# A change to a kernel

A Trainium2 kernel in raw Bass. Each change is traced through the code before it is run; then its result is given, and at the end why.

## The inputs

From the reference program:

~~~python
kernel_name = 'mk_conv_attn_hybrid_d2_conv_nchw128_r2_6cfd5d'
~~~

The reference program's inputs, by name, type and shape:

~~~text
x: float32 [2, 64, 32, 32]
L0_conv_Wq: float32 [64, 64]
L0_conv_bq: float32 [64]
L0_conv_Wk: float32 [64, 64]
L0_conv_bk: float32 [64]
L0_conv_Wv: float32 [64, 64]
L0_conv_bv: float32 [64]
L0_conv_Wo: float32 [64, 64]
L0_conv_bo: float32 [64]
L0_conv_gn_w: float32 [64]
L0_conv_gn_b: float32 [64]
L1_attn_v_matrix: float32 [4, 8, 1, 64, 64]
L1_attn_q_matrix: float32 [4, 8, 1, 64, 64]
L1_ffn_router_w: float32 [64, 8]
L1_ffn_router_b: float32 [8]
L1_ffn_expert_w: float32 [8, 64, 64]
L1_ffn_expert_b: float32 [8, 64]
~~~

## The kernel

This version passes the check below. Parts that the changes do not touch are left out, as marked.

~~~python
from contextlib import ExitStack
from concourse import mybir
ALU = mybir.AluOpType
ACT = mybir.ActivationFunctionType
AX_X = mybir.AxisListType.X
AX_XY = mybir.AxisListType.XY
AX_XYZ = mybir.AxisListType.XYZ
F32 = mybir.dt.float32
F32R = mybir.dt.float32r
BF16 = mybir.dt.bfloat16
U32 = mybir.dt.uint32
P = 128
B = 2
C = 64
# ... lines 15 to 17 left out
NH = 512
HALVES = N // NH
TT = N // P
QB = 256
QT = QB // P
# ... lines 23 to 27 left out
LAYERS = 4
NHEAD = 8
E = 8
# ... lines 31 to 69 left out
PV_BANK = 7
P_RING = 8
IN_REST = 10
IN_GATES = 12
PROJ_BANKS = (1, 3, 2)
CEN_BANKS = (0, 2, 4, 5)
# ... lines 76 to 84 stand in the diff
BY_POOL = [i for i in range(B, len(MOE) - B) if i % 3 == 2]
BY_DVE = [i for i in range(len(MOE)) if i not in BY_POOL]
SCALED = 6
def conv_attn_hybrid_kernel(nc, x, wqk, sel, wv, wo, cols, bv_row, vt, q_pairs, router, expw, expb, rb_row, consts, cbf, ones, out):
    with ExitStack() as ctx:
        def sb(name, shape, dt=F32):
            return ctx.enter_context(nc.sbuf_tensor(name, shape, dt))
# ... lines 92 to 94 left out
        psum = ctx.enter_context(nc.psum_tensor("psum", [P, 8, 512], F32))
# ... lines 96 to 107 left out
        vt_sb = sb("vt_sb", [P, LAYERS, 2, NHEAD // 2 * C])
        q_pair = sb("q_pair", [P, LAYERS, NHEAD // 2, C])
        rw_sb = sb("rw_sb", [P, B * E])
        expw_sb = sb("expw_sb", [P, E // 2, C])
        expb_sb = sb("expb_sb", [P, P])
        rb_sb = sb("rb_sb", [P, E])
# ... lines 114 to 116 left out
        weight_sb = sb("weight_sb", [P, E])
        cbf_sb = sb("cbf_sb", [P, 1 + E // 2, P], BF16)
# ... lines 119 to 136 left out
        o_sb = sb("o_sb", [P, 2, QB])
# ... lines 138 to 144 left out
        scaled = spare_q[:, 5 * N:5 * N + SCALED * NH].rearrange("p (i n) -> p i n", n=NH)
        spare = probs[:].rearrange("p u j n -> p (u j n)").rearrange("p (a n) -> p a n", n=N)
        t1, z_t, t2 = (spare[:, i, :] for i in range(1, 4))
# ... lines 148 to 151 left out
        bn = sb("bn", [P, N // QB, 6])
# ... lines 153 to 160 left out
        gram = sb("gram", [P, C])
        gv = sb("gv", [P, B, NHEAD // 2, C])
# ... lines 163 to 165 left out
        tt_f = sb("tt_f", [P, C])
        cen_rw = sb("cen_rw", [P, P + B * E])
        lg = sb("lg", [P, TT * B, E])
        lg2 = sb("lg2", [P, TT * B, E])
        m1 = sb("m1", [P, TT * B])
        m2 = sb("m2", [P, TT * B])
        cand = sb("cand", [P, TT * B, E])
        pick = sb("pick", [P, TT * B])
        hot1 = sb("hot1", [P, TT * B, E])
        hot2 = sb("hot2", [P, TT * B, E])
        dlt = sb("dlt", [P, TT * B])
# ... lines 177 to 182 stand in the diff
        expb_part = sb("expb_part", [P, 3, P], BF16)
        expb_rest = sb("expb_rest", [P, P])
        names = (
            "warm w_rep_zero in_x0 in_x1 in_w in_cols in_eye in_wqk1 in_v in_c in_bv idle_ready eye_rep_ready tops_zero marks_ready w_rep_ready  fill_ready padded in_fill "
            "eps_ready attn_t_by_act share_ready halves_zero in_gates maxima_done small_full rep_cols_ready rep_full rep_act rep_dve rep_pool first_row_in ident_r_ready v_out parts0 parts0_in parts1 in_rest zeroed_v v_ready qk_full v_full "
            "slot_full slot_free st_full st_done rden_ready normed late_rows_full late_row_in late_t_full late_normed last_full last_normed attn_t_full attn_t_copied pv_done o_copied out_written pool_chain max_split "
# ... lines 189 to 195 stand in the diff
        mrow_in = [sem(f"mrow_in{i}") for i in range(2)]
        parts_out = [sem(f"parts_out{b}") for b in range(B)]
        def max_jobs(g):
            start = LEAD + TOGETHER * (g + sum(e < g for e in CATCH_UP))
            return [v for v in range(start, start + TOGETHER * (1 + (g in CATCH_UP))) if v < UNITS]
        def max_of(v):
# ... lines 202 to 263 left out
        def _(sp):
# ... lines 265 to 272 left out
            def ones_rows(b):
                sp.wait_ge(S["fill_ready"], 1)
                sp.wait_ge(S["padded"], 2 * (b + 1))
                slots = slice(1, PP) if b == 0 else slice(PP, B * PP)
                for i in range(2):
                    at = HEAD_AT * i + TOP_ROW
                    sp.dma_start(kop[at:at + SPLIT, slots, :].rearrange("p a (c n) -> p (a c) n", n=NH).bitcast(F32),
                                 fill[:, 0:1, :].broadcast_to([SPLIT, HALVES * (slots.stop - slots.start), NH])
# ... lines 281 to 285 left out
            def operands(slot):
# ... lines 287 to 289 left out
                for i in range(2):
                    q, k = 2 * pp + i, H + 2 * pp + i
                    for op, v, at, first, size in ((qop, q, 0, 0, 2 * DH), (kop, k, 0, 0, 2 * DH),
# ... lines 293 to 295 left out
                        sp.dma_start(op[to:to + size, slot, :].bitcast(F32),
                                     rows[first:first + size, v, :]).then_inc(ops_in[slot], 16)
# ... lines 298 to 323 left out
            for at, source in ((weight_sb[:], consts[:, 6 * P:6 * P + E]), (cen_rw[:, 0:P], consts[:, P:2 * P]),
                               (rw_sb[:], router), (wo_sb[:], wo), (expw_sb[:], expw),
                               (rb_sb[:], rb_row),
                               (eye2_sb[:], consts[:, 6 * P + E:])):
                sp.dma_start(at, source).then_inc(S["in_rest"], 16)
            max_rows(8)
            sp.dma_start(vt_sb[:], vt).then_inc(S["in_rest"], 16)
# ... lines 331 to 333 left out
            for b in range(B):
                for part_ in range(3):
                    to, at = b * HALF_ROWS + part_ * E, (part_ * B + b) * E
                    sp.dma_start(expb_sb[to:to + E, :], expb[at:at + E, :]).then_inc(S["in_gates"], 16)
                    sp.dma_start(select[to:to + E, :, :],
# ... lines 339 to 347 left out
        def _(pe):
# ... lines 349 to 369 left out
            def half_queries_and_keys(hf, c):
                return nc.tensor.matmul(psum[:, 4 + hf, c * QB:(c + 1) * QB], wqk_sb[:, 0, :],
                                        x_sb[:, hf * NH + c * QB:hf * NH + (c + 1) * QB], start=True, stop=True,
                                        skip_group_check=True)
# ... lines 374 to 510 left out
            def project(i):
# ... lines 512 to 520 left out
                nc.tensor.matmul(psum[:, PROJ_BANKS[i], 0:(end - first) * P], wo_sb[:],
                                 attn_t[:, first * P:end * P], start=True, stop=True,
                                 skip_group_check=True).then_inc(S["proj_full"], 1)
# ... lines 524 to 543 left out
            for g in range(FIRST_WIDE):
# ... lines 545 to 564 left out
                for hf, v in enumerate(jobs[2:]):
# ... lines 566 to 568 left out
                    for c in range(HALVES):
                        if g:
                            fill(PV_BANK, QB, False)
# ... lines 572 to 612 left out
            nc.tensor.matmul(psum[:, 6, 0:B * E], centre, rw_sb[:], start=True, stop=True).then_inc(S["crw_full"], 1)
            def column(bank, left, right, start, stop):
                return nc.tensor.matmul(psum[:, bank, 0:1], left, right, start=start, stop=stop, skip_group_check=True)
            def subtract_mean(i):
                first, end = PIECES[i]
                n = (end - first) * P
                nc.tensor.matmul(psum[:, PROJ_BANKS[i], 0:n], ident, neg_mean[:].broadcast_to([P, n]),
                                 start=False, stop=True, skip_group_check=True).then_inc(S["centred"], 1)
# ... lines 621 to 633 left out
            for n, i in enumerate(LN1_ORDER):
                pe.wait_ge(S["t1_ready"], n + 1)
                for t in range(QUARTER):
                    last = nc.tensor.matmul(psum[:, CEN_BANKS[i], t * P:(t + 1) * P],
                                            t1[:, (QUARTER * i + t) * P:(QUARTER * i + t + 1) * P], centre,
                                            start=True, stop=True, skip_group_check=True)
                last.then_inc(S["cen1_full"], 1)
            keep_warm(22, PV_BANK)
            def image(b):
                return slice(b * C, (b + 1) * C)
            for t in range(TT):
                pe.wait_ge(S["z_ready"], t // QUARTER + 1)
                for b in range(B):
                    last = nc.tensor.matmul(psum[image(b), 6, 0:C], z[:, t, image(b)], z[:, t, image(b)],
                                            start=t == 0, stop=t == TT - 1, skip_group_check=True)
            last.then_inc(S["gram0_full"], 1)
            def tokens_to_channels(c):
                for t in range(4 * c, 4 * c + 4):
                    last = nc.tensor.transpose(psum[:, PROJ_BANKS[c], (t % 4) * P:(t % 4 + 1) * P], z[:, t, :], ident)
                last.then_inc(S["zt_full"], 1)
            def by_image(bank, left, right):
                for b in range(B):
                    last = nc.tensor.matmul(psum[image(b), bank, 0:C], left[image(b), :], right[image(b), :],
                                            start=True, stop=True, skip_group_check=True)
                return last
            for l in range(LAYERS):
# ... lines 660 to 671 stand in the diff
                        if k % 2 == 0:
                            pe.wait_ge(S[("gv_act", "gv_dve")[b]], 2 * l + k // 2 + 1)
                        last = nc.tensor.matmul(psum[image(b), 4, 0:C], q_pair[:, l, k, :], gv[:, b, k, :],
                                                start=False, stop=k == NHEAD // 2 - 1, skip_group_check=True)
                last.then_inc(S["m_full"], 1)
                pe.wait_ge(S["w_ready"], l + 1)
                if l < LAYERS - 1:
                    by_image(6, gram, w_l).then_inc(S["u_full"], 1)
                    by_image(7, w_l, tt_l if l else eye2_sb).then_inc(S["tt_full"], 1)
                    pe.wait_ge(S["u_ready"], l + 1)
                    by_image(5, w_l, u_l).then_inc(S["gram_full"], 1)
                    if l < 2:
                        tokens_to_channels(l)
                else:
# ... lines 686 to 699 stand in the diff
                last.then_inc(S["cen2_full"], 1)
            keep_warm(44, YT_BANKS[3])
            for c in range(2):
                if c:
                    keep_warm(10, YT_BANKS[3])
                pe.wait_ge(S["y_ready"], TT * B // 2 * (c + 1))
                for b in range(B):
                    for t in range(4 * c, 4 * c + 4):
                        last = nc.tensor.transpose(psum[:, YT_BANKS[2 * c + b], (t % 4) * P:(t % 4 + 1) * P],
                                                   y[:, t, b, :, :], ident)
# ... lines 710 to 728 stand in the diff
                if r in BY_DVE:
                    pe.wait_ge(S["scaled_dve"], BY_DVE.index(r) + 1)
                elif r >= 0:
                    pe.wait_ge(S["gb_copied"], BY_POOL.index(r) + 1)
            def gates_over_rows(i):
                c, b, k = MOE[i]
                rows = slice(b * HALF_ROWS, (b + 1) * HALF_ROWS)
                nc.tensor.matmul(psum[:, GB_BANKS[i % len(GB_BANKS)], :], select[rows, k, :],
                                 gate_t[rows, c * NH:(c + 1) * NH], start=True, stop=True).then_inc(S["gb_full"], 1)
            def expert_bias(c):
                for s in range(3):
                    nc.tensor.matmul(psum[:, MOE_BANKS[c], :], expb_part[:, s, :],
                                     gate_t[:, c * NH:(c + 1) * NH], start=s == 0, stop=False,
                                     skip_group_check=True)
            def experts(first):
                pair = range(first, first + B)
                for r in pair:
                    if r in BY_DVE:
                        pe.wait_ge(S["scaled_dve"], BY_DVE.index(r) + 1)
                    else:
                        pe.wait_ge(S["scaled_pool"], BY_POOL.index(r) + 1)
                for r in pair:
                    c, b, k = MOE[r]
                    nc.tensor.matmul(psum[b * C:(b + 1) * C, MOE_BANKS[c], :], expw_sb[:, k, :],
                                     scaled[:, r % SCALED, :], start=False, stop=k == E // 2 - 1,
                                     skip_group_check=True).then_inc(S["moe_done"], 1)
            def broadcasts(first, end):
                for i in range(first, end):
                    gate_bank_free(i)
                for i in range(first, end):
# ... lines 759 to 770 stand in the diff
            pool.wait_ge(S["pool_chain"], 1)
            nc.gpsimd.memset(v_aug[:, 0:TT // 2, :, :, :], 0.0).then_inc(S["pool_chain"], 1)
            pool.wait_ge(S["in_eye"], 16)
            for w in range(2):
                for i in range(2):
                    nc.gpsimd.tensor_copy(
                        eye_rep[:, w, HEAD_AT * i:HEAD_AT * i + TOP_ROW].rearrange("p (r d) -> p r d", d=DH),
                        ident.rearrange("p (o d v) -> p o d v", o=1, d=DH)[:, :, :, w * H + i]
                        .broadcast_to([P, COMBOS, DH])).then_inc(S["eye_rep_ready"], 1)
# ... lines 780 to 786 left out
            def pad(b):
                slots = slice(1, PP) if b == 0 else slice(PP, B * PP)
# ... lines 789 to 792 left out
            for hf in range(HALVES):
                at = slice(hf * NH, (hf + 1) * NH)
                pool.wait_ge(S["parts0_in"], 2 * (hf + 1))
                nc.gpsimd.tensor_tensor(part[1][:, 0, at].bitcast(F32R), rest[:, 0, at], part[0][:, 0, at],
                                        ALU.subtract).then_inc(S["parts0"], 1)
            pool.wait_ge(S["rep_act"], len(CHUNKS) + 1)
            nc.gpsimd.tensor_tensor(qop[:, 0, NH:], rep_q1[:], rep_part[:, BY_POOL_CHUNK, :], ALU.add).then_inc(S["rep_pool"], 1)
            chain = [3]
            def link(ins):
                chain[0] += 1
                ins.then_inc(S["pool_chain"], 1)
                pool.wait_ge(S["pool_chain"], chain[0])
            split_done = {}
            def split(first, parts, rest_, last_inc):
                link(nc.gpsimd.tensor_copy(parts[0], first))
                link(nc.gpsimd.tensor_tensor(rest_, first, parts[0], ALU.subtract))
                link(nc.gpsimd.tensor_copy(parts[1], rest_))
                nc.gpsimd.tensor_tensor(parts[2], rest_, parts[1], ALU.subtract).then_inc(S[last_inc], 1)
                split_done[last_inc] = split_done.get(last_inc, 0) + 1
                pool.wait_ge(S[last_inc], split_done[last_inc])
            def normalize(blk):
# ... lines 814 to 816 left out
                nc.gpsimd.tensor_tensor(dst.rearrange("p t (h d) -> p t h d", h=2),
                                        o_tok[:, blk % TOKEN_RING, :, 0:DH].rearrange("p (t h) d -> p t h d", h=2),
                                        rden[:, blk % TOKEN_RING, :, :].rearrange("p t (h o) -> p t h o", o=1)
                                        .broadcast_to([P, HT, 2, DH]), ALU.mult).then_inc(S["normed"], 1)
            for blk in range(len(BLOCKS)):
# ... lines 822 to 826 left out
                if blk < DIRECT or blk == LAST:
# ... lines 828 to 832 left out
                    link(nc.gpsimd.tensor_copy(top, value))
                    nc.gpsimd.tensor_tensor(wide[:, :, :, TOP_ROW + 1:TOP_ROW + 2], value, top.bitcast(F32),
                                            ALU.subtract).then_inc(S["max_split"], 1)
                else:
# ... lines 837 to 840 left out
                    link(nc.gpsimd.tensor_copy(top.bitcast(F32R), value))
                    nc.gpsimd.tensor_tensor(low.bitcast(F32R), value, top, ALU.subtract).then_inc(S["max_split"], 1)
                pool.wait_ge(S["max_split"], blk + 1)
                if blk == 0:
# ... lines 845 to 847 left out
                    nc.gpsimd.tensor_tensor(v_at, v_at,
                                            bv_sb[:].rearrange("p (o h d) -> p o h d", o=1, d=DH).broadcast_to([P, TT, B * H, DH]),
                                            ALU.add).then_inc(S["v_ready"], 1)
                    pool.wait_ge(S["v_ready"], 1)
                if blk == DIRECT:
                    nc.gpsimd.memset(select.bitcast(U32), 0).then_inc(S["halves_zero"], 1)
                    nc.gpsimd.memset(expb_sb[:], 0.0).then_inc(S["halves_zero"], 1)
                    nc.gpsimd.memset(gate_part[:].bitcast(U32), 0).then_inc(S["gate_zeroed"], 1)
                    pool.wait_ge(S["gate_zeroed"], 1)
                for hf in range(HALVES if blk == 1 else 0):
                    at = slice(hf * NH, (hf + 1) * NH)
                    pool.wait_ge(S["st_done"], st_index["qk", hf, 0] + 1)
                    link(nc.gpsimd.tensor_copy(part[0][:, 1, at].bitcast(F32R), rest[:, 1, at]))
                    nc.gpsimd.tensor_tensor(part[1][:, 1, at].bitcast(F32R), rest[:, 1, at], part[0][:, 1, at],
                                            ALU.subtract).then_inc(S["parts1"], 1)
                    pool.wait_ge(S["parts1"], hf + 1)
                    if hf == HALVES - 1:
                        pad(1)
                if blk == 11:
                    pool.wait_ge(S["in_eye"], 16)
                    pool.wait_ge(S["in_rest"], 16 * IN_REST)
# ... lines 869 to 874 stand in the diff
                if i >= SCALED:
                    pool.wait_ge(S["moe_done"], i - SCALED + 1)
                if n == 0:
                    pool.wait_ge(S["yt_ready"], 4)
                nc.gpsimd.tensor_tensor(scaled[:, i % SCALED, :], gate_copy[:, n % 2, :],
                                        yt2[:, b, c * NH:(c + 1) * NH], ALU.mult).then_inc(S["scaled_pool"], 1)
                pool.wait_ge(S["scaled_pool"], n + 1)
        @block.scalar
        def _(act):
            act.wait_ge(S["warm"], 1)
            nc.scalar.activation(warm[:, 1:2], warm[:, 0:1], ACT.Exp).then_inc(S["warm"], 1)
# ... lines 886 to 894 left out
            for hf in range(HALVES):
                act.wait_ge(S["qk_full"], hf + 1)
                at = slice(hf * NH, (hf + 1) * NH)
# ... lines 898 to 902 left out
            for hf in range(2):
                act.wait_ge(S["v_full"], hf + 1)
                nc.scalar.activation(v_aug[:, 4 * hf:4 * hf + 4, :, :, 0:DH].rearrange("p t b h d -> p t (b h) d"),
                                     psum[:, 6 + hf, :].rearrange("p (t h d) -> p t h d", t=4, d=DH),
                                     ACT.Copy).then_inc(S["v_out"], 1)
            def copy_output(blk):
# ... lines 909 to 913 left out
                nc.scalar.activation(o_sb[:, blk % 2, :], psum[:, PV_BANK, 0:QB], ACT.Copy).then_inc(S["o_copied"], 1)
            for q, (kind, n, h) in enumerate(ST_JOBS):
                act.wait_ge(S["st_full"], q + 1)
                bank = st_banks(q)[0]
                if kind == "unit":
                    act.wait_ge(S["pv_done"], n - P_RING + 1)
                    last = nc.scalar.activation(probs[:, n % P_RING, :, :], psum[:, bank:bank + 2, :], ACT.Exp, scale=SCALE)
                elif kind == "scores":
                    if n >= P_RING:
                        act.wait_ge(S["pv_done"], n - P_RING + 1)
                    last = nc.scalar.activation(probs[:, n % P_RING, h, :], psum[:, bank, :], ACT.Exp, scale=SCALE)
                elif kind == "max_r":
                    b, pp, qh = BLOCKS[n]
                    for i in range(2):
                        at = HEAD_AT * i + TOP_ROW
                        last = nc.scalar.activation(qop[at:at + SPLIT, b * PP + pp, qh * NH:(qh + 1) * NH],
                                                    psum[at:at + SPLIT, bank, :], ACT.Copy)
                        if i == 0:
                            last.then_inc(S["first_row_in"], 1)
                elif kind == "max_t":
                    if n >= DIRECT + 2:
                        act.wait_ge(mrow_in[n % 2], 32 * ((n - DIRECT) // 2))
                    last = nc.scalar.activation(max_row[:, n % 2, :], psum[0:SPLIT * 2 * HT, bank, 0:P], ACT.Copy)
# ... lines 937 to 939 left out
                else:
                    if n >= TOKEN_RING:
                        act.wait_ge(S["normed"], n + 1 - TOKEN_RING)
                    last = nc.scalar.activation(o_tok[:, n % TOKEN_RING, :, :],
                                                psum[:, bank, 0:QT * P].rearrange("p (a v) -> p a v", v=VW)[:, :, 0:DH + 1],
                                                ACT.Copy)
# ... lines 946 to 952 left out
            nc.scalar.activation(attn_t[:, first * P:end * P], psum[:, ATTN_T_BANKS[2], 0:(end - first) * P],
                                 ACT.Copy).then_inc(S["attn_t_by_act"], 1)
            act.wait_ge(S["crw_full"], 1)
            nc.scalar.activation(cen_rw[:, P:], psum[:, 6, 0:B * E], ACT.Copy).then_inc(S["crw_ready"], 1)
# ... lines 957 to 963 left out
            nc.scalar.activation(root[:, 0:1], psum[:, 5, 0:1], ACT.Sqrt, bias=eps_col[:]).then_inc(S["root_ready"], 1)
            for n, i in enumerate(LN1_ORDER):
                act.wait_ge(S["cen1_full"], n + 1)
                nc.scalar.activation(sq[:, QUARTER * i:QUARTER * (i + 1), :],
                                     psum[:, CEN_BANKS[i], 0:QUARTER * P].rearrange("p (t c) -> p t c", c=P),
# ... lines 969 to 985 stand in the diff
                nc.scalar.activation(sq[:, at, :], cen2[:, at, 0:P], ACT.Square).then_inc(S["sq2_ready"], 1)
            roots(2, TT * B)
            nc.scalar.activation(warm[:, 1:2], warm[:, 0:1], ACT.Exp).then_inc(S["warm"], 1)
# ... lines 989 to 996 stand in the diff
                                         scale=rstd[:, t * B + b:t * B + b + 1]).then_inc(S["y_ready"], 1)
            for i in range(4):
                c, b = divmod(i, 2)
# ... lines 1000 to 1009 stand in the diff
                nc.scalar.activation(gate_copy[:, n % 2, :], psum[:, GB_BANKS[i % len(GB_BANKS)], :],
                                     ACT.Copy).then_inc(S["gb_copied"], 1)
        @block.vector
        def _(dve):
            V = nc.vector
            chain = [0]
            def link(ins):
                chain[0] += 1
                ins.then_inc(S["dve_chain"], 1)
                dve.wait_ge(S["dve_chain"], chain[0])
# ... lines 1020 to 1027 left out
            for w in range(2):
                for i in range(2):
                    last = V.tensor_copy(w_rep[:, w, HEAD_AT * i:HEAD_AT * i + TOP_ROW].rearrange("p (r d) -> p r d", d=DH),
                                         wqk_sb[:, 0:1, :].rearrange("p o (d v) -> p o d v", d=DH)[:, :, :, w * H + i]
                                         .broadcast_to([P, COMBOS, DH]))
# ... lines 1033 to 1036 left out
            V.tensor_reduce(rep_cols[:, 2:3], by_head[:, :, 2 * DH:4 * DH], AX_XY, ALU.add,
                            negate=True).then_inc(S["marks_ready"], 1)
            V.tensor_reduce(rep_cols[:, 3:4], by_row[:, :, 1:4:2, :], AX_XYZ, ALU.add,
                            negate=True).then_inc(S["marks_ready"], 1)
            dve.wait_ge(S["tops_zero"], 1)
            V.tensor_reduce(tops[:, 1:2], by_head[:, :, TOP_ROW:SCORE_ROWS], AX_XY, ALU.add).then_inc(S["marks_ready"], 1)
            dve.wait_ge(S["marks_ready"], 3)
            dve.wait_ge(S["small_full"], 1)
            V.tensor_tensor(rep_cols[:, 0:2], psum[:, SMALL_BANK, 0:2], tops[:], ALU.add).then_inc(S["rep_cols_ready"], 1)
            dve.wait_ge(S["rep_cols_ready"], 1)
            V.tensor_tensor(rep_cols[:, 4:6], rep_cols[:, 0:2], rep_cols[:, 2:4], ALU.mult).then_inc(S["rep_cols_ready"], 1)
            for i in range(BY_POOL_CHUNK):
# ... lines 1049 to 1051 left out
                V.scalar_tensor_tensor(out=(kop if w else qop)[:, 0, hf * NH:(hf + 1) * NH], in0=psum[:, 4 + i, :],
                                       scalar=rep_cols[:, w:w + 1], in1=rep_part[:, i, :], op0=ALU.add,
                                       op1=ALU.add).then_inc(S["rep_dve"], 1)
            def denominators(blk):
                for first, end in divided_at(blk):
                    dve.wait_ge(S["st_done"], st_index["out_t", end - 1, 0] + 1)
                    at = slice(first % TOKEN_RING, first % TOKEN_RING + end - first)
                    if end > TOKEN_RING:
                        dve.wait_ge(S["normed"], end - TOKEN_RING)
                    V.reciprocal(rden[:, at, :, :].rearrange("p k t h -> p k (t h)"),
# ... lines 1062 to 1068 left out
            for v in range(UNITS):
                blk, t, h = max_of(v)
                i = blk % 2
                for c in range(HALVES):
                    m = HALVES * v + c
                    dve.wait_ge(S["slot_full"], m + 1)
                    V.tensor_reduce(half_max[:, i, c, h * HT + t:h * HT + t + 1], psum[:, m % MAX_BANKS, :], AX_X, ALU.max,
# ... lines 1076 to 1083 left out
            def late_copy(blk):
                dve.wait_ge(S["pv_done"], TT * (blk + 1))
                dve.wait_ge(S["st_full"], st_index["out_t", blk - 2, 0] + 1)
                V.tensor_copy(o_sb[:, blk % 2, :], psum[:, PV_BANK, 0:QB]).then_inc(S["o_copied"], 1)
            def divided(blk, bank):
                b, pp, qh = BLOCKS[blk]
                o = psum[:, bank, 0:QT * P].rearrange("p (t h v) -> p t h v", t=HT, h=2)
                link(V.reciprocal(rden[:, blk % TOKEN_RING, :, :], o[:, :, :, DH]))
                return V.tensor_tensor(attn[:, qh * HT:(qh + 1) * HT, b, pp * 2 * DH:(pp + 1) * 2 * DH]
                                       .rearrange("p t (h d) -> p t h d", h=2), o[:, :, :, 0:DH],
                                       rden[:, blk % TOKEN_RING, :, :].rearrange("p t (h o) -> p t h o", o=1)
                                       .broadcast_to([P, HT, 2, DH]), ALU.mult)
# ... lines 1096 to 1112 left out
            V.tensor_scalar(x_sb[:], x_sb[:], cols_sb[:, 3:4], None, ALU.add).then_inc(S["x_shifted"], 1)
# ... lines 1114 to 1119 left out
            def statistics(i):
                first, end = PIECES[i]
                dve.wait_ge(S["proj_full"], i + 1)
                for n in range(first // QT, end // QT):
                    at = n * QB - first * P
                    last = V.bn_stats(bn[:, n, :], psum[:, PROJ_BANKS[i], at:at + QB])
# ... lines 1126 to 1133 left out
            link(statistics(2))
# ... lines 1135 to 1137 left out
            def reciprocal_root(i, variance, scale, out, n):
                v, y0, w = var_eps[:, 0:n], root[:, 0:n], newton[:, 0:n]
                if i == 0:
                    dve.wait_ge(S["root_ready"], 1)
                    V.reciprocal(y0, y0).then_inc(S["dve_chain"], 1)
                    chain[0] += 1
                    V.tensor_scalar(v, variance, scale, EPS, ALU.mult, ALU.add).then_inc(S["dve_chain"], 1)
                    chain[0] += 1
                    dve.wait_ge(S["dve_chain"], chain[0])
                else:
                    link(V.tensor_scalar(v, variance, scale, EPS, ALU.mult, ALU.add))
                    dve.wait_ge(S["root_ready"], i + 1)
                    link(V.reciprocal(y0, y0))
                link(V.tensor_tensor(w, y0, y0, ALU.mult))
                link(V.scalar_tensor_tensor(out=w, in0=w, scalar=-0.5, in1=v, op0=ALU.mult, op1=ALU.mult))
                return V.scalar_tensor_tensor(out=out, in0=w, scalar=1.5, in1=y0, op0=ALU.add, op1=ALU.mult)
            link(reciprocal_root(0, psum[:, 5, 0:1], 1.0, grstd[:], 1))
            link(V.tensor_tensor(gain[:], grstd[:], cols_sb[:, 2:3], ALU.mult))
            dve.wait_ge(S["x_shifted"], 1)
            for i in LN1_ORDER:
                at = slice(i * QB, (i + 1) * QB)
                piece = i - 1 if i >= 2 else 0
                dve.wait_ge(S["centred"], (3, 1, 2)[piece])
                V.scalar_tensor_tensor(out=t1[:, at], in0=psum[:, PROJ_BANKS[piece], at.start - PIECES[piece][0] * P:at.stop - PIECES[piece][0] * P],
                                       scalar=gain[:], in1=x_sb[:, at], op0=ALU.mult, op1=ALU.add).then_inc(S["t1_ready"], 1)
            def token_rstd(norm):
                for n, i in enumerate(LN1_ORDER if norm == 1 else range(4)):
                    dve.wait_ge(S[f"sq{norm}_ready"], n + 1)
                    last = V.tensor_reduce(ssq[:, 4 * i:4 * i + 4],
                                           sq[:, QUARTER * i:QUARTER * (i + 1), :].rearrange("p t (b c) -> p (t b) c", b=B),
                                           AX_X, ALU.add)
# ... lines 1169 to 1171 left out
            link(token_rstd(1))
            for i in range(4):
                V.tensor_tensor(z[:, QUARTER * i:QUARTER * (i + 1), :].rearrange("p t (b c) -> p t b c", b=B),
                                psum[:, CEN_BANKS[i], 0:QUARTER * P].rearrange("p (t b c) -> p t b c", b=B, c=C),
                                rstd[:, 4 * i:4 * i + 4].rearrange("p (t b o) -> p t b o", b=B, o=1)
                                .broadcast_to([P, QUARTER, B, C]), ALU.mult).then_inc(S["z_ready"], 1)
# ... lines 1178 to 1187 stand in the diff
                    dve.wait_ge(S["u_full"], l + 1)
# ... lines 1189 to 1198 stand in the diff
            def halves(step):
                for c in range(2):
                    dve.wait_ge(S["dve_chain"], chain[0] - 1)
                    chain[0] += 1
                    step(c).then_inc(S["dve_chain"], 1)
            def of(v, c):
                return v[:, c * G8:(c + 1) * G8]
            def over_e(v, c):
                return of(v, c).rearrange("p (a o) -> p a o", o=1).broadcast_to([P, G8, E])
            def over_tokens(v):
                return v[:].rearrange("p (o e) -> p o e", o=1).broadcast_to([P, G8, E])
            dve.wait_ge(S["in_rest"], 16 * IN_REST)
            V.tensor_tensor(lg[:].rearrange("p (t b) e -> p t b e", b=B),
                            cen2[:, :, P:P + B * E].rearrange("p t (b e) -> p t b e", b=B),
                            rstd[:].rearrange("p (t b o) -> p t b o", b=B, o=1).broadcast_to([P, TT, B, E]),
                            ALU.mult).then_inc(S["logits_read"], 1)
            dve.wait_ge(S["logits_read"], 1)
# ... lines 1216 to 1258 stand in the diff
                dve.wait_ge(S["yt_ready"], 2 * c + b + 1)
                if i >= SCALED:
# ... lines 1261 to 1266 stand in the diff
            dve.wait_ge(S["moe_done"], len(MOE))
            for first, end in OUT_PIECES[1:]:
                V.tensor_tensor(res[:, first:end], psum[:, MOE_BANKS[1], first - NH:end - NH], t2[:, first:end],
                                ALU.add).then_inc(S["out_done"], 1)
def kernel(**inputs):
    import numpy as np
# ... lines 1273 to 1289 left out
    bv_row = np.broadcast_to(np.tile(get["bv"], B), (P, P))
    v, q = get["attn_v_matrix"][:, :, 0], get["attn_q_matrix"][:, :, 0]
    by_parity = v.reshape(LAYERS, NHEAD // 2, 2, C, C)
    vt = np.tile(by_parity.transpose(4, 0, 2, 1, 3).reshape(C, LAYERS, 2, NHEAD // 2 * C), (B, 1, 1, 1))
    q_pairs = q.reshape(LAYERS, NHEAD // 2, 2, C, C).transpose(2, 4, 0, 1, 3).reshape(P, LAYERS, NHEAD // 2, C)
    cen_r = diag(get["ffn_router_w"])
    expw = get["ffn_expert_w"].reshape(E // 2, 2 * C, C).transpose(1, 0, 2)
    expb = np.zeros((P, P), f32)
    expb[:3 * B * E] = np.tile(diag(get["ffn_expert_b"]), (3, 1))
    rb_row = np.broadcast_to(get["ffn_router_b"], (P, E))
# ... lines 1300 to 1303 left out
    consts = np.concatenate([eye, centre, -avg, avg, diag(np.ones((C, C), f32)), eye * (N * NHEAD),
                             np.broadcast_to(np.arange(E, 0, -1, dtype=f32), (P, E)), np.tile(np.eye(C, dtype=f32), (B, 1))], 1)
    select = np.zeros((P, B * E // 2, P), f32)
    for s in range(3):
        for b in range(B):
            for e in range(E):
                select[(s * B + b) * E + e, b * (E // 2) + e // 2, (e % 2) * C:(e % 2 + 1) * C] = 1
# ... lines 1311 to 1333 left out
~~~

## The check

Each version is built for the chip and then run in the instruction-level simulator with its race detector on. The run must end, and the outputs must be finite and agree with the reference within bounds. A version can fail by a data race, a semaphore race, a deadlock, NaN or inf, wrong values, a read of memory that it has not written, or a refusal by the build. The simulator fills memory that was never written with NaN and refuses most reads of bytes that still belong to an earlier tile.

## Change 1, to the kernel above

~~~diff
--- before.py
+++ after.py
@@ -76,9 +76,11 @@
 QUARTER = N // P // 4
 LN1_ORDER = (2, 3, 0, 1)
 PIECES = ((0, 4), (4, 6), (6, 8))
+GV_BANKS = ((7, 5), (0, 2))
+T2_BANKS = (0, 1, 6, 7)
 YT_BANKS = (6, 7, 0, 1)
-GT_BANKS = (2, 5)
-GB_BANKS = (3, 4, 0, 1, 5, 2)
+GT_BANKS = (2, 7)
+GB_BANKS = (3, 4, 2, 5, 0, 1)
 MOE_BANKS = (6, 7)
 OUT_PIECES = ((0, NH), (NH, NH + QB), (NH + QB, N))
 MOE = [(c, b, k) for c in range(2) for k in range(E // 2) for b in range(B)]
@@ -177,6 +179,7 @@
         ed = sb("ed", [P, TT * B])
         gate1 = sb("gate1", [P, TT * B])
         gates = sb("gates", [P, TT * B, E])
+        first_gate = sb("first_gate", [P, TT * B, E])
         gate_rest = sb("gate_rest", [P, TT * B, E])
         gate_part = sb("gate_part", [P, TT, P], BF16)
         gate_t = sb("gate_t", [P, N], BF16)
@@ -189,7 +192,7 @@
             "dve_chain proj_full crw_full crw_ready mean_ready off_full mean_full neg_mean_ready off_sq_ready var_full centred off_avg_ready "
             "x_shifted t1_ready cen1_full sq1_ready z_ready gram0_full zt_full zt_ready gv_full gv_act gv_dve "
             "m_full w_ready u_full u_ready tt_full tt_ready gram_full gram_ready attn2_full t2_ready cen2_full sq2_ready "
-            "y_ready yt_full yt_ready logits_read delta_ready exp2_ready gate_zeroed gate_split gt_full "
+            "y_ready yt_full yt_ready logits_read delta_ready exp2_ready first_gated gate_zeroed gate_split gt_full "
             "gt0_ready var_ready root_ready rstd_ready gt1_ready gb_full gb_copied scaled_dve scaled_pool moe_done out_done expb_split").split()
         S = {n: sem(n) for n in names}
         ops_in = [sem(f"ops_in{slot}") for slot in range(B * PP)]
@@ -660,12 +663,13 @@
                 pe.wait_ge(S["gram_ready"], l + 1)
                 if l:
                     pe.wait_ge(S["tt_ready"], l)
-                for b in range(B):
-                    for odd in range(2):
-                        last = nc.tensor.matmul(psum[odd * C:(odd + 1) * C, (7, 5)[b], 0:NHEAD // 2 * C],
-                                                gram[image(b), :], vt_sb[image(b), l, odd, :],
-                                                start=True, stop=True, skip_group_check=True)
-                    last.then_inc(S["gv_full"], 1)
+                for half in range(2):
+                    for b in range(B):
+                        for odd in range(2):
+                            last = nc.tensor.matmul(psum[odd * C:(odd + 1) * C, GV_BANKS[half][b], 0:2 * C],
+                                                    gram[image(b), :], vt_sb[image(b), l, odd, 2 * half * C:2 * (half + 1) * C],
+                                                    start=True, stop=True, skip_group_check=True)
+                        last.then_inc(S["gv_full"], 1)
                 nc.tensor.matmul(psum[:, 4, 0:C], ident_n, eye2_sb[:], start=True, stop=False, skip_group_check=True)
                 for k in range(NHEAD // 2):
                     for b in range(B):
@@ -686,14 +690,14 @@
                     by_image(7, tt_l, w_l).then_inc(S["tt_full"], 1)
             pe.wait_ge(S["tt_ready"], LAYERS)
             pe.wait_ge(S["zt_ready"], 2)
-            for c in range(2):
+            for i in range(4):
                 for b in range(B):
-                    last = nc.tensor.matmul(psum[image(b), c, :], tt_f[image(b), :], z_t[image(b), c * NH:(c + 1) * NH],
-                                            start=True, stop=True, skip_group_check=True)
+                    last = nc.tensor.matmul(psum[image(b), T2_BANKS[i], 0:QB], tt_f[image(b), :],
+                                            z_t[image(b), i * QB:(i + 1) * QB], start=True, stop=True, skip_group_check=True)
                 last.then_inc(S["attn2_full"], 1)
             pe.wait_ge(S["crw_ready"], 1)
             for i in range(4):
-                pe.wait_ge(S["t2_ready"], i // 2 + 1 if i < 3 else 3)
+                pe.wait_ge(S["t2_ready"], i + 1)
                 for t in range(QUARTER * i, QUARTER * (i + 1)):
                     last = nc.tensor.matmul(cen2[:, t, 0:P + B * E], t2[:, t * P:(t + 1) * P], cen_rw[:],
                                             start=True, stop=True, skip_group_check=True)
@@ -710,19 +714,20 @@
                     last.then_inc(S["yt_full"], 1)
             keep_warm(3, GB_BANKS[0])
             pe.wait_ge(S["logits_read"], 1)
-            for c in range(2):
+            def gates_to_channels(c):
                 pe.wait_ge(S["gate_split"], c + 1)
+                if c:
+                    pe.wait_ge(S["yt_ready"], YT_BANKS.index(GT_BANKS[1]) + 1)
                 for t in range(TT // 2):
                     last = nc.tensor.transpose(psum[:, GT_BANKS[c], t * P // 2:(t + 1) * P // 2].bitcast(BF16),
                                                gate_part[:, c * TT // 2 + t, :], ident_bf)
                 last.then_inc(S["gt_full"], 1)
+            gates_to_channels(0)
             pe.wait_ge(S["gt0_ready"], 1)
             pe.wait_ge(S["expb_split"], 1)
             def gate_bank_free(i):
                 if i < len(GB_BANKS) and GB_BANKS[i] in YT_BANKS:
                     pe.wait_ge(S["yt_ready"], YT_BANKS.index(GB_BANKS[i]) + 1)
-                if i < len(GB_BANKS) and GB_BANKS[i] == GT_BANKS[1]:
-                    pe.wait_ge(S["gt1_ready"], 1)
                 if i == len(MOE) // 2:
                     pe.wait_ge(S["gt1_ready"], 1)
                 r = i - len(GB_BANKS)
@@ -759,12 +764,21 @@
                     gates_over_rows(i)
             broadcasts(0, 4)
             expert_bias(0)
-            broadcasts(4, SCALED)
-            for first in range(0, len(MOE), B):
-                if first == len(MOE) // 2:
-                    expert_bias(1)
-                experts(first)
-                broadcasts(first + SCALED, min(first + SCALED + B, len(MOE)))
+            broadcasts(4, 6)
+            experts(0)
+            broadcasts(6, 8)
+            experts(2)
+            gates_to_channels(1)
+            experts(4)
+            broadcasts(8, 12)
+            experts(6)
+            expert_bias(1)
+            broadcasts(12, 14)
+            experts(8)
+            broadcasts(14, 16)
+            experts(10)
+            experts(12)
+            experts(14)
         @block.gpsimd
         def _(pool):
             nc.gpsimd.memset(eye_rep[:], 0.0).then_inc(S["pool_chain"], 1)
@@ -869,6 +883,12 @@
                     nc.gpsimd.tensor_tensor(off_avg, ident, neg_avg, ALU.add).then_inc(S["off_avg_ready"], 1)
                     pool.wait_ge(S["in_gates"], 16 * IN_GATES)
                     split(expb_sb[:], [expb_part[:, s, :] for s in range(3)], expb_rest[:], "expb_split")
+            pool.wait_ge(S["share_ready"], 2)
+            for c in range(2):
+                at = slice(c * TT, (c + 1) * TT)
+                nc.gpsimd.tensor_tensor(first_gate[:, at, :], hot1[:, at, :],
+                                        gate1[:, at].rearrange("p (a o) -> p a o", o=1).broadcast_to([P, TT, E]),
+                                        ALU.mult).then_inc(S["first_gated"], 1)
             for n, i in enumerate(BY_POOL):
                 c, b, k = MOE[i]
                 pool.wait_ge(S["gb_copied"], n + 1)
@@ -969,17 +989,17 @@
                                      ACT.Square).then_inc(S["sq1_ready"], 1)
             roots(1, TT * B)
             for l in range(LAYERS):
-                act.wait_ge(S["gv_full"], 2 * l + 1)
-                for k in range(0, NHEAD // 2, 2):
-                    nc.scalar.activation(gv[:, 0, k:k + 2, :],
-                                         psum[:, 7, k * C:(k + 2) * C].rearrange("p (j c) -> p j c", c=C),
+                for half in range(2):
+                    act.wait_ge(S["gv_full"], 4 * l + 2 * half + 1)
+                    nc.scalar.activation(gv[:, 0, 2 * half:2 * half + 2, :],
+                                         psum[:, GV_BANKS[half][0], 0:2 * C].rearrange("p (j c) -> p j c", c=C),
                                          ACT.Copy).then_inc(S["gv_act"], 1)
+                if l in (1, 2):
+                    act.wait_ge(S["zt_full"], l)
+                    nc.scalar.activation(z_t[:, (l - 1) * NH:l * NH], psum[:, PROJ_BANKS[l - 1], :], ACT.Copy).then_inc(S["zt_ready"], 1)
                 act.wait_ge(S["tt_full"], l + 1)
                 nc.scalar.activation(tt_l[:] if l < LAYERS - 1 else tt_f[:], psum[:, 7, 0:C],
                                      ACT.Copy).then_inc(S["tt_ready"], 1)
-                if l < 2:
-                    act.wait_ge(S["zt_full"], l + 1)
-                    nc.scalar.activation(z_t[:, l * NH:(l + 1) * NH], psum[:, PROJ_BANKS[l], :], ACT.Copy).then_inc(S["zt_ready"], 1)
             for i in range(4):
                 act.wait_ge(S["cen2_full"], i + 1)
                 at = slice(QUARTER * i, QUARTER * (i + 1))
@@ -989,8 +1009,8 @@
             act.wait_ge(S["logits_read"], 1)
             for t in range(TT):
                 if t == TT - 3:
-                    act.wait_ge(S["delta_ready"], 1)
-                    nc.scalar.activation(ed[:], dlt[:], ACT.Exp).then_inc(S["exp2_ready"], 1)
+                    act.wait_ge(S["delta_ready"], 2)
+                    nc.scalar.activation(ed[:], m2[:], ACT.Exp).then_inc(S["exp2_ready"], 1)
                 for b in range(B):
                     nc.scalar.activation(y[:, t, b, :, :],
                                          cen2[:, t:t + 1, b * C:(b + 1) * C].broadcast_to([P, 2, C]), ACT.Copy,
@@ -1000,10 +1020,11 @@
                 act.wait_ge(S["yt_full"], i + 1)
                 nc.scalar.activation(yt2[:, b, c * NH:(c + 1) * NH], psum[:, YT_BANKS[i], :],
                                      ACT.Copy).then_inc(S["yt_ready"], 1)
-            act.wait_ge(S["gt_full"], 2)
-            nc.scalar.activation(gate_t[:, NH:], psum[:, GT_BANKS[1], 0:NH // 2].bitcast(BF16),
-                                 ACT.Copy).then_inc(S["gt1_ready"], 1)
             for n, i in enumerate(BY_POOL):
+                if i == BY_POOL[2]:
+                    act.wait_ge(S["gt_full"], 2)
+                    nc.scalar.activation(gate_t[:, NH:], psum[:, GT_BANKS[1], 0:NH // 2].bitcast(BF16),
+                                         ACT.Copy).then_inc(S["gt1_ready"], 1)
                 act.wait_ge(S["gb_full"], i + 1)
                 if n >= 2:
                     act.wait_ge(S["scaled_pool"], n - 1)
@@ -1178,10 +1199,10 @@
             dve.wait_ge(S["gram0_full"], 1)
             V.tensor_copy(gram[:], psum[:, 6, 0:C]).then_inc(S["gram_ready"], 1)
             for l in range(LAYERS):
-                dve.wait_ge(S["gv_full"], 2 * l + 2)
-                for k in range(0, NHEAD // 2, 2):
-                    V.tensor_copy(gv[:, 1, k:k + 2, :],
-                                  psum[:, 5, k * C:(k + 2) * C].rearrange("p (j c) -> p j c", c=C)).then_inc(S["gv_dve"], 1)
+                for half in range(2):
+                    dve.wait_ge(S["gv_full"], 4 * l + 2 * half + 2)
+                    V.tensor_copy(gv[:, 1, 2 * half:2 * half + 2, :],
+                                  psum[:, GV_BANKS[half][1], 0:2 * C].rearrange("p (j c) -> p j c", c=C)).then_inc(S["gv_dve"], 1)
                 dve.wait_ge(S["m_full"], l + 1)
                 V.tensor_scalar(w_l[:], psum[:, 4, 0:C], 1.0 / (N * NHEAD), None, ALU.mult).then_inc(S["w_ready"], 1)
                 if l < LAYERS - 1:
@@ -1189,10 +1210,10 @@
                     V.tensor_copy(u_l[:], psum[:, 6, 0:C]).then_inc(S["u_ready"], 1)
                     dve.wait_ge(S["gram_full"], l + 1)
                     V.tensor_copy(gram[:], psum[:, 5, 0:C]).then_inc(S["gram_ready"], 1)
-            for first, size in ((0, NH), (NH, QB), (NH + QB, QB)):
-                dve.wait_ge(S["attn2_full"], first // NH + 1)
-                V.tensor_tensor(t2[:, first:first + size], psum[:, first // NH, first % NH:first % NH + size],
-                                t1[:, first:first + size], ALU.add).then_inc(S["t2_ready"], 1)
+            for i in range(4):
+                at = slice(i * QB, (i + 1) * QB)
+                dve.wait_ge(S["attn2_full"], i + 1)
+                V.tensor_tensor(t2[:, at], psum[:, T2_BANKS[i], 0:QB], t1[:, at], ALU.add).then_inc(S["t2_ready"], 1)
             token_rstd(2).then_inc(S["rstd_ready"], 1)
             dve.wait_ge(S["rstd_ready"], 1)
             G8 = TT * B // 2
@@ -1216,43 +1237,52 @@
             halves(lambda c: V.tensor_tensor(of(lg, c), of(lg, c), over_tokens(rb_sb), ALU.add))
             def largest_of(logits, largest):
                 halves(lambda c: V.tensor_reduce(of(largest, c), of(logits, c), AX_X, ALU.max))
-            def weigh_places(logits, largest):
-                halves(lambda c: V.tensor_tensor(of(cand, c), of(logits, c), over_e(largest, c), ALU.is_equal))
-                halves(lambda c: V.tensor_tensor(of(cand, c), of(cand, c), over_tokens(weight_sb), ALU.mult))
-                halves(lambda c: V.tensor_reduce(of(pick, c), of(cand, c), AX_X, ALU.max))
-            def one_hot(hot):
-                halves(lambda c: V.tensor_tensor(of(hot, c), over_tokens(weight_sb), over_e(pick, c), ALU.is_equal))
             largest_of(lg, m1)
-            weigh_places(lg, m1)
-            one_hot(hot1)
+            halves(lambda c: V.tensor_tensor(of(lg, c), of(lg, c), over_e(m1, c), ALU.subtract))
+            halves(lambda c: V.scalar_tensor_tensor(out=of(cand, c), in0=of(lg, c), scalar=0.0, in1=over_tokens(weight_sb),
+                                                    op0=ALU.is_equal, op1=ALU.mult))
+            halves(lambda c: V.tensor_reduce(of(pick, c), of(cand, c), AX_X, ALU.max))
+            halves(lambda c: V.tensor_tensor(of(hot1, c), over_tokens(weight_sb), over_e(pick, c), ALU.is_equal))
             halves(lambda c: V.scalar_tensor_tensor(out=of(lg2, c), in0=of(hot1, c), scalar=-3e38, in1=of(lg, c),
                                                     op0=ALU.mult, op1=ALU.add))
-            largest_of(lg2, m2)
-            dve.wait_ge(S["dve_chain"], chain[0])
-            V.tensor_tensor(dlt[:], m2[:], m1[:], ALU.subtract).then_inc(S["delta_ready"], 1)
-            weigh_places(lg2, m2)
-            dve.wait_ge(S["exp2_ready"], 1)
-            V.tensor_scalar(gate1[:], ed[:], 1.0, None, ALU.add).then_inc(S["share_ready"], 1)
-            one_hot(hot2)
-            dve.wait_ge(S["share_ready"], 1)
-            V.reciprocal(gate1[:], gate1[:]).then_inc(S["share_ready"], 1)
-            halves(lambda c: V.tensor_tensor(of(hot2, c), of(hot2, c), over_e(ed, c), ALU.mult))
-            halves(lambda c: V.tensor_tensor(of(gates, c), of(hot1, c), of(hot2, c), ALU.add))
-            dve.wait_ge(S["share_ready"], 2)
-            halves(lambda c: V.tensor_tensor(of(gates, c), of(gates, c), over_e(gate1, c), ALU.mult))
-            dve.wait_ge(S["gate_zeroed"], 1)
+            for c in range(2):
+                dve.wait_ge(S["dve_chain"], chain[0] - 1 + c)
+                V.tensor_reduce(of(m2, c), of(lg2, c), AX_X, ALU.max).then_inc(S["delta_ready"], 1)
             def by_tile(v, c):
                 return of(v, c).rearrange("p (t b) e -> p t b e", b=B)
             def gp(s, c):
                 return gate_part[:, c * TT // 2:(c + 1) * TT // 2, :].rearrange("p t (b r) -> p t b r", b=B)[:, :, :, s * E:(s + 1) * E]
-            halves(lambda c: V.tensor_copy(gp(0, c), by_tile(gates, c)))
-            halves(lambda c: V.tensor_tensor(by_tile(gate_rest, c), by_tile(gates, c), gp(0, c), ALU.subtract))
-            halves(lambda c: V.tensor_copy(gp(1, c), by_tile(gate_rest, c)))
-            for c in range(2):
-                dve.wait_ge(S["dve_chain"], chain[0] - 1 + c)
+            def second_places(c):
+                dve.wait_ge(S["delta_ready"], c + 1)
+                link(V.tensor_tensor(of(cand, c), of(lg2, c), over_e(m2, c), ALU.is_equal))
+                link(V.tensor_tensor(of(cand, c), of(cand, c), over_tokens(weight_sb), ALU.mult))
+            def second_hot(c):
+                link(V.tensor_reduce(of(pick, c), of(cand, c), AX_X, ALU.max))
+                link(V.tensor_tensor(of(hot2, c), over_tokens(weight_sb), over_e(pick, c), ALU.is_equal))
+            def split_gates(c):
+                link(V.tensor_tensor(of(hot2, c), of(hot2, c), over_e(dlt, c), ALU.mult))
+                dve.wait_ge(S["first_gated"], c + 1)
+                link(V.tensor_tensor(of(gates, c), of(first_gate, c), of(hot2, c), ALU.add))
+                link(V.tensor_copy(gp(0, c), by_tile(gates, c)))
+                link(V.tensor_tensor(by_tile(gate_rest, c), by_tile(gates, c), gp(0, c), ALU.subtract))
+                link(V.tensor_copy(gp(1, c), by_tile(gate_rest, c)))
                 V.tensor_tensor(gp(2, c), by_tile(gate_rest, c), gp(1, c), ALU.subtract).then_inc(S["gate_split"], 1)
+            second_places(0)
+            dve.wait_ge(S["exp2_ready"], 1)
+            V.tensor_scalar(gate1[:], ed[:], 1.0, None, ALU.add).then_inc(S["share_ready"], 1)
+            link(V.tensor_reduce(of(pick, 0), of(cand, 0), AX_X, ALU.max))
+            dve.wait_ge(S["share_ready"], 1)
+            V.reciprocal(gate1[:], gate1[:]).then_inc(S["share_ready"], 1)
+            V.tensor_tensor(of(hot2, 0), over_tokens(weight_sb), over_e(pick, 0), ALU.is_equal).then_inc(S["dve_chain"], 1)
+            chain[0] += 1
+            dve.wait_ge(S["share_ready"], 2)
+            link(V.tensor_tensor(dlt[:], ed[:], gate1[:], ALU.mult))
+            dve.wait_ge(S["gate_zeroed"], 1)
+            split_gates(0)
+            second_places(1)
             dve.wait_ge(S["gt_full"], 1)
             V.tensor_copy(gate_t[:, 0:NH], psum[:, GT_BANKS[0], 0:NH // 2].bitcast(BF16)).then_inc(S["gt0_ready"], 1)
+            second_hot(1)
             for n, i in enumerate(BY_DVE):
                 c, b, k = MOE[i]
                 dve.wait_ge(S["gb_full"], i + 1)
@@ -1261,6 +1291,8 @@
                     dve.wait_ge(S["moe_done"], i - SCALED + 1)
                 V.tensor_tensor(scaled[:, i % SCALED, :], psum[:, GB_BANKS[i % len(GB_BANKS)], :],
                                 yt2[:, b, c * NH:(c + 1) * NH], ALU.mult).then_inc(S["scaled_dve"], 1)
+                if i == BY_DVE[1]:
+                    split_gates(1)
                 if i == BY_DVE[-3]:
                     dve.wait_ge(S["moe_done"], len(MOE) // 2)
                     V.tensor_tensor(res[:, 0:NH], psum[:, MOE_BANKS[0], :], t2[:, 0:NH], ALU.add).then_inc(S["out_done"], 1)
~~~

### Trace

1. Hunks in order.
 - Constants: GV_BANKS, T2_BANKS new; GT_BANKS (2,5) to (2,7); GB_BANKS (3,4,0,1,5,2) to (3,4,2,5,0,1).
 - SBUF: `first_gate`, 16*8*4 = 512 B per partition. Semaphore: `first_gated`.
 - PE gv: four groups per layer, banks 7, 5, 0, 2.
 - PE attn2: four pieces in banks 0, 1, 6, 7; t2 waits become i+1.
 - PE gates: `gates_to_channels(c)`; the gt1_ready wait tied to GB_BANKS is gone; a yt_ready wait for c=1.
 - PE tail: the loop becomes an explicit sequence.
 - Pool: first_gate = hot1 * gate1.
 - ACT: gv copies, z_t one layer later, Exp from m2, the gt1 copy moved before BY_POOL[2].
 - DVE: gv copies, t2 pieces, router arithmetic, split_gates(1) inside the expert loop.

2. gv counts. With N=1024, TT=8, each layer increments gv_full four times: half0 b0, half0 b1, half1 b0, half1 b1. ACT waits 4l+1 and 4l+3, DVE 4l+2 and 4l+4. At l=0 that is 1,3 and 2,4; at l=3, 13,15 and 14,16. Each reader increments twice a layer, and PE waits `2 * l + k // 2 + 1` at k=0 and 2. The counts agree.

3. gv banks. Could a group overwrite unread data? Banks 0 and 2 held cen1 results, which DVE reads for z; PE passed `z_ready` up to 4 in the gram loop. Bank 7 holds tt, read by ACT under tt_ready, and PE waits `tt_ready, l` before the next layer. Bank 5 holds gram, covered by gram_ready l+1. All four gv banks are read before the k=0 and k=2 matmuls finish, so the tt, gram and next-layer writes follow.

4. z_t moved. ACT at l=1 waits zt_full 1, issued by PE at the end of l=0; at l=2 it waits 2, from the end of l=1. PE does not need zt_ready until after all layers. No cycle arises, and banks 1 and 3 are not gv banks.

5. attn2. Bank 0 last held gv half1, read by ACT under gv_act. Bank 1 is covered by `zt_ready, 2`, bank 6 by the u_ready wait at l=2, and bank 7 by `tt_ready, LAYERS`. DVE waits attn2_full 1..4, PE waits t2_ready 1..4, and sizes are QB=256 throughout. The later yt writes into 6, 7, 0, 1 come after t2_ready 4.

6. Router arithmetic. lg becomes lg - m1, so the maximum is exactly 0 and `is_equal` with 0.0 marks it. lg2 masks it by -3e38, and m2 is then l2 - l1, so Exp(m2) replaces Exp(dlt). gate1 = 1/(1+ed), dlt = ed*gate1, and gates = hot1*gate1 + hot2*dlt: the same values. `halves` waits chain-1, so each half sees its own predecessor complete. m2 half 0 waits chain-1, half 1 waits chain. ACT waits delta_ready 2.

7. first_gate. Pool waits share_ready 2, the reciprocal's completion. hot1 is complete by then because the lg2 steps waited for it. Pool slices c*8..c*8+8 match G8=8, and all operands are SBUF. DVE waits `first_gated, c + 1` before its read. gate1 is not rewritten. hot2 half 0 is covered by the link on dlt.

8. Tail, deadlock question. BY_POOL = 2, 5, 8, 11. DVE does i=0, 1, then split_gates(1), which needs only Pool's first_gated 2, and continues. PE experts(2) needs scaled_pool 1 (i=2, gb_full 3) and the third DVE product; both arrive. gates_to_channels(1) needs gate_split 2 and yt_ready 2. ACT copies i=2 and i=5, then waits gt_full 2. broadcasts(8,12) waits gt1_ready, which ACT gives. In broadcasts(14,16), r=8 and 9 are handled before experts(10). DVE i=14 wants moe_done 9, and experts(8) brings it to 10. No cycle.

9. GT bank 7. It held yt copy 1. `YT_BANKS.index(7) + 1` = 2 covers ACT's read. expert_bias(1) writes bank 7 after broadcasts(8,12), whose i=8 waits gt1_ready. Ordered.

10. Bank 6, the target of `expert_bias(0)`. PE put the first yt transposes there (YT_BANKS[0]=6), and ACT reads it in `yt2[...] , psum[:, YT_BANKS[i], :]` at i=0, incrementing yt_ready to 1. What makes PE hold back its start=True write to `psum[:, MOE_BANKS[0], :]`? `expert_bias` contains no wait. Before the change, broadcasts(0,4) used banks 3,4,0,1, so gate_bank_free waited yt_ready 3 and 4, which also freed bank 6. Now it uses 3,4,2,5. By hand: i=0 bank 3, not in YT_BANKS; i=1 bank 4, no; i=2 bank 2, no; i=3 bank 5, no. r is negative, so no other wait. The yt_ready waits now come at i=4 and 5, after expert_bias(0).

11. Does another chain order it? PE's earlier waits since the bank 6 transposes are y_ready 16, logits_read, gate_split 1, gt0_ready 1 and expb_split.
 - gate_split 1 comes from DVE split_gates(0), which needs exp2_ready (ACT at t=5, before the yt copies), first_gated (Pool after share_ready) and gate_zeroed.
 - gt0_ready needs gt_full 1 only.
 - expb_split is done in Pool's blk 11 work.
 - yt_ready is waited by DVE only inside the BY_DVE loop, after gt0_ready, and by Pool only after first_gated.

 None passes through the yt copy. ACT's read of bank 6 and PE's write of bank 6 are unordered, on the same quadrants. The Trainium skill's PSUM page says such an overlap between engines is not arbitrated and needs a semaphore guard by bank and quadrant.

12. Other banks of the first broadcasts: bank 2 is freed by gt0_ready, banks 3, 4, 5 by y_ready and logits_read, and banks 0, 1 by yt_ready 3 and 4 at i=4, 5. Only bank 6 lacks cover.

13. Weighing. gv, attn2, router, first_gate and the tail order close. The one fault is the lost implicit yt_ready wait before expert_bias(0). ACT's copy may in practice finish first, but nothing states it, so the race detector should report it before any value could differ. The forecast is a data race on PSUM bank 6.

Verdict before the run: it fails with a data race (chance of passing: 8 in 100).

### Result

The version failed with a data race.

~~~text
PsumBankConflict: PSUM bank conflict (core 0): PE WRITE(psum) and the earlier Activation READ(psum) both use PSUM bank 6, partitions 0-31, and nothing orders them: the earlier instruction is Activation instruction #348 and engine PE is only synchronized with Activation instructions through #347.
Prior Instruction I-3867 : ACT Activation wait:S[yt_full]>=1 out=[dt.float32@early_set+2048:[[8192, 128], [1, 512]]] in=[dt.float32@psum_set+3072:[[4096, 128], [1, 512]], 0, 1, 0] func=ActivationFunctionType.Copy  update:S[yt_ready]++1
Current Instruction I-2669 :  PE Matmult out=[dt.float32@psum_set+3072:[[4096, 128], [1, 512]]] in=[dt.bfloat16@gate_t_set:[[1024, 128], [1, 512]], dt.bfloat16@expb_part_set:[[384, 128], [1, 128]]] start_tensor_calc=True stop_tensor_calc=False tile_size=(128, 128) tile_position=(0, 0) 
~~~

## Trying a fix

Steps 10 and 11 found this. PE instruction I-2669, reading `expb_part`, is `expert_bias(0)`; Activation #348, I-3867, is the first `yt_ready` copy. PE is synchronized only through #347, so `expert_bias` must itself wait until its bank's copy has read it.

~~~diff
--- before.py
+++ after.py
@@ -742,4 +742,5 @@
                                  gate_t[rows, c * NH:(c + 1) * NH], start=True, stop=True).then_inc(S["gb_full"], 1)
             def expert_bias(c):
+                pe.wait_ge(S["yt_ready"], YT_BANKS.index(MOE_BANKS[c]) + 1)
                 for s in range(3):
                     nc.tensor.matmul(psum[:, MOE_BANKS[c], :], expb_part[:, s, :],
~~~

The wait is for `yt_ready` 1 at bank 6 and 2 at bank 7, so the first write to bank 6 follows ACT's copy. PE has already issued all yt transposes, and ACT's four copies need no gate bank, so no cycle arises. The second wait repeats the one in `gates_to_channels(1)`. The new gate banks and the reordered tail count out by hand; the remaining risk is a conflict resting on left-out lines that this stop hid. Chance of passing: 90 in 100.

The patched version passed the check.

The run confirms that the wait in `expert_bias` cures the fault, with no later conflict in the simulator; the patched version was not run on a chip. What is given up is starting `expert_bias(0)` before ACT's first yt copy ends. The forecast's "need no gate bank" holds as a statement about waits: three of the copies read banks 7, 0 and 1, which `GT_BANKS` and `GB_BANKS` also name, but at that point the banks hold the `yt` transposes, and the copies wait only for `yt_full`. A wait before the call would also serve.

## Why change 1 failed

The deciding rule is from the Trainium skill's PSUM page: accesses by two engines to one bank and quadrant need a semaphore between them, because the hardware does not arbitrate. Before the change, `gate_bank_free` supplied it as a side effect: banks 0 and 1 in `broadcasts(0, 4)` waited for `yt_ready` 3 and 4, past the bank 6 copy. A chip could raise `PSUM_COLLISION` or give `yt2` overwritten data (not run).

The trace in hindsight. The trace's forecast of a data race was right. Steps 10 and 11 decided it, and both hold. Step 12 rests partly on left-out lines: the banks under `cen2` are not printed, so its cover for banks 3, 4 and 5 by `y_ready` and `logits_read` is a likely reading of the layout. Step 6's "the same values" is too strong: `m1` is now subtracted before the second place is compared, and two unequal logits can round to the same difference, so `hot2` could pick another expert. The patched version keeps the gv banks, the attn2 pieces, the router arithmetic and the tail order, and its pass bears out the ordering in steps 2 to 9 in the simulator and shows that the outputs agree with the reference within bounds.

To carry over. When a bank rotation is reordered and its waits depend on which bank comes up, list which waits move later, and check every unguarded write between their old and new places for a bank that those waits had also been freeing.
